# A change to a kernel

A Trainium2 kernel in raw Bass. Each change is traced through the code before it is run; then its result is given, and at the end why.

## The inputs

From the reference program:

~~~python
kernel_name = 'mk_vit_tower_d2_tok_img256_r4_b7e58d'
~~~

The reference program's inputs, by name, type and shape:

~~~text
x: float32 [8, 3, 128, 128]
L0_tok_Wp: float32 [768, 64]
L0_tok_bp: float32 [64]
L0_tok_W1: float32 [2, 64]
L0_tok_b1: float32 [64]
L0_tok_W2: float32 [64, 64]
L0_tok_b2: float32 [64]
L0_attn_gamma: float32 [64]
L0_attn_beta: float32 [64]
L0_attn_Wq: float32 [64, 256]
L0_attn_Wk: float32 [64, 256]
L0_attn_Wv: float32 [64, 256]
L0_attn_Wg: float32 [64, 256]
L0_attn_bg: float32 [256]
L0_attn_Wo: float32 [256, 64]
L0_attn_bo: float32 [64]
L0_ffn_Wr: float32 [64, 64]
L0_ffn_br: float32 [64]
L0_ffn_W1: float32 [64, 64, 128]
L0_ffn_b1: float32 [64, 128]
L0_ffn_W2: float32 [64, 128, 64]
L0_ffn_b2: float32 [64, 64]
L1_attn_W1: float32 [64, 64]
L1_attn_W2: float32 [64, 64]
L1_attn_bias: float32 [64]
L1_attn_memory_weights: float32 [41, 64]
L1_ffn_route_id: int32 [64]
L1_ffn_Wi: float32 [128, 64]
L1_ffn_bi: float32 [128]
L1_ffn_Wr: float32 [2, 16, 128, 128]
L1_ffn_br: float32 [2, 16, 128]
L1_ffn_Ws: float32 [2, 1, 128, 128]
L1_ffn_bs: float32 [2, 1, 128]
L1_ffn_Wo: float32 [64, 128]
L1_ffn_bo: float32 [64]
~~~

## The kernel

This version passes the check below. Parts that the changes do not touch are left out, as marked.

~~~python
from contextlib import ExitStack
import concourse.bass as bass
from concourse import mybir
F32 = mybir.dt.float32
F32R = mybir.dt.float32r
BF16 = mybir.dt.bfloat16
I32 = mybir.dt.int32
U32 = mybir.dt.uint32
ALU = mybir.AluOpType
ACT = mybir.ActivationFunctionType
AX = mybir.AxisListType
P = 128
B, CH, IMG, PATCH = 8, 3, 128, 16
NP = IMG // PATCH
T = NP * NP
N = B * T
J = N // P
TJ = T // J
D = 64
HEADS, HC = 8, 32
E, HID = 64, 128
TAPS = 40
PAIRS = TAPS // 2 + 1
NL, NE = 2, 16
EPS = 1e-5
SCALE = 1.0 / (HC ** 0.5) / (T ** 0.5)
POS = dict(grid=(3, N), pos_w1=(3, D))
EARLY = dict(ident=(P, P), fold=(P, D), pos_w2=(D + 2, D), gamma=(P, 1), beta=(P, 1),
             bg=(P, HEADS), expert_no=(P, E), off_head=(D, D), part_no=(P, 1), bo_row=(P, D))
LATE = dict(route=(P, T), wr=(D + 1, E), b1_t=(HID, E), b2e=(E, D), w2c=(P, D), mw_t=(P, PAIRS + 1), w1c=(D, D),
            bias_row=(P, D), wi_t=(D, HID), bi=(HID, 1), bs=(HID, NL), ws=(HID, NL * HID), br=(NE, NL * HID),
            wo2_t=(HID, D), bo2_row=(P, D))
KB = CH * PATCH * PATCH // P
Z_BANKS = (0, 2, 5, 7)
Y_BANKS = (3, 6, 4, 1)
QUAD = len(Z_BANKS)
RING = 6
LEAD = 4
# ... lines 39 to 55 stand in the diff
CHUNK = GROUPS // J
PITCH = 40
# ... lines 58 to 65 stand in the diff
            return ctx.enter_context(nc.sbuf_tensor(name, shape, dt))
        def sem(name):
            return ctx.enter_context(nc.semaphore(name))
        banks = ctx.enter_context(nc.psum_tensor("banks", [P, 8, 512], F32))
        bank = [banks[:, i, :] for i in range(8)]
        gates_dram = nc.dram_tensor("gates_dram", (E, N), F32, kind="Internal")
# ... lines 72 to 82 stand in the diff
        grid = part(pos_table, POS, "grid")
        pos_w1 = part(pos_table, POS, "pos_w1")
        pos_w2 = part(early, EARLY, "pos_w2")
        gamma = part(early, EARLY, "gamma")
        beta = part(early, EARLY, "beta")
# ... lines 88 to 91 left out
        bo_row = part(early, EARLY, "bo_row")
# ... lines 93 to 95 left out
        b2e = part(late, LATE, "b2e")
        w2c = part(late, LATE, "w2c")
# ... lines 98 to 108 stand in the diff
        patches = wide[:, 0:KB * N].rearrange("p (k n) -> p k n", k=KB)
        wp = sb("wp", [P, KB, D])
        zeros = sb("zeros", [P, N], BF16)
        pos_hid = sb("pos_hid", [D + 2, N])
        room = sb("room", [P, 5 * TJ * D])
        emb_half = room[:, 9 * N:10 * N]
        h0b = sb("h0b", [P, J, D])
        h1 = sb("h1", [P, J, D])
        h2b = sb("h2b", [P, J, D])
        h3b = sb("h3b", [P, J, D])
        h4 = sb("h4", [P, J, D])
        stats = sb("stats", [P, J, 6])
        mean_var = sb("mean_var", [P, J, 2])
        std = sb("std", [P, J])
        rstd = sb("rstd", [P, J])
        eps = sb("eps", [P, 2])
        table_turn = sb("table_turn", [P, 2])
        centred = sb("centred", [P, J, D])
        xn = sb("xn", [P, J, D])
        mn_t = sb("mn_t", [P, 2, P])
# ... lines 129 to 145 left out
        x2_one = sb("x2_one", [D + 1, N])
        x2_two = sb("x2_two", [P, N])
        w1_two = sb("w1_two", [P, E // 2, HID])
        hb = sb("hb", [HID, HELD, N])
        w2e = sb("w2e", [HID, E, D])
# ... lines 151 to 157 left out
        chosen = sb("chosen", [P, 2, J, E])
        comb = sb("comb", [P, J, E])
        gates_sb = room[:, 0:RING * N].rearrange("p (i n) -> p i n", i=RING)
        c_t = room[0:D, 9 * N:10 * N]
        prod = wide[:, 5 * N:7 * N].rearrange("p (i n) -> p i n", i=2)
        half = sb("half", [P, N])
        mw_rel = sb("mw_rel", [P, PAIRS])
# ... lines 165 to 176 stand in the diff
        spaced_two = sb("spaced_two", [HID, GROUPS * PITCH])
        spaced = (wide[:, 0:GROUPS * PITCH], spaced_two[:, :])
        w_own = sb("w_own", [HID, OWN, NL, HID])
        w_room = room[:, 6 * N:9 * N].rearrange("p (g l o) -> p g l o", l=NL, o=HID)
        w_qkvg_old = w_qkvg[:, :, :, :].rearrange("p m h d -> p (m h d)").rearrange("p (g l o) -> p g l o", l=NL, o=HID)
# ... lines 182 to 188 stand in the diff
        dma_routed_sp = [sem(f"dma_routed_sp{c}") for c in range(J)]
        dma_w1 = [sem(f"dma_w1_{k}") for k in range(4)]
        zeroed = sem("zeroed")
        pool_step = sem("pool_step")
        dve_step = sem("dve_step")
        pos_made = sem("pos_made")
# ... lines 195 to 206 stand in the diff
        vt_made = sem("vt_made")
        vt_act = sem("vt_act")
# ... lines 209 to 214 left out
        att_turned = sem("att_turned")
        att_t_ready = sem("att_t_ready")
        o_made = sem("o_made")
        o_gated = sem("o_gated")
        h1_made = sem("h1_made")
# ... lines 220 to 225 stand in the diff
        bias_kept = sem("bias_kept")
        logit_made = sem("logit_made")
        table_step = sem("table_step")
# ... lines 229 to 236 stand in the diff
        out_made = sem("out_made")
        prod_ready = sem("prod_ready")
        acc_ready = sem("acc_ready")
        logits_read = sem("logits_read")
        t3_made = sem("t3_made")
        x3_turned = sem("x3_turned")
# ... lines 243 to 248 stand in the diff
        conv_kept = sem("conv_kept")
# ... lines 250 to 258 stand in the diff
        h4_ready = sem("h4_ready")
        h_kept = sem("h_kept")
        h1_kept = sem("h1_kept")
# ... lines 262 to 266 left out
        def groups(l, first, count):
            return spaced[l][:, first * PITCH:(first + count) * PITCH].rearrange("p (g c) -> p g c", c=PITCH)[:, :, 0:NP]
        def window(l, g):
# ... lines 270 to 276 stand in the diff
            return sum(1 for k in DVE_RELUS if k < n)
        by_expert = I["wr_t"].rearrange("h (l e) o -> h l e o", l=NL)
# ... lines 279 to 315 left out
        def _(pool):
            steps = [0]
            def kept(ins):
                steps[0] += 1
                ins.then_inc(pool_step, 1)
                pool.wait_ge(pool_step, steps[0])
            filled = [0]
            def fill(tile, value):
                filled[0] += 1
                nc.gpsimd.memset(tile, value).then_inc(zeroed, 1)
                pool.wait_ge(zeroed, filled[0])
            fill(zeros[:, :], 0.0)
            fill(pos_hid[D:D + 2, :], 1.0)
            fill(eps[:, 0:1], EPS)
# ... lines 330 to 335 stand in the diff
            pool.wait_ge(c_kept, 1)
            kept(nc.gpsimd.tensor_tensor(mw_rel[:, :], mw_t[:, 0:PAIRS], mw_t[:, PAIRS:PAIRS + 1].to_broadcast([P, PAIRS]), ALU.subtract))
            kept(nc.gpsimd.tensor_tensor(wc[:, :, :], mw_rel[:, 0:PE_PAIRS].unsqueeze(2).to_broadcast([P, PE_PAIRS, D]),
                                         w2c.unsqueeze(1).to_broadcast([P, PE_PAIRS, D]), ALU.mult))
            kept(nc.gpsimd.tensor_copy(wc[0:D, 0, :], w1c))
# ... lines 341 to 347 stand in the diff
            pool.wait_ge(proj_made, 2 * 4)
            pool.wait_ge(o_made, 2)
            pool.wait_ge(h1_made, 1)
            for k, g in enumerate(range(OWN, GROUPS)):
                pool.wait_ge(prod_ready, min(LATE_PACE[0] + k * LATE_PACE[1] // LATE_PACE[2], E // 2 + 1))
                fetch_routed(pool, dma_routed, g)
        @block.scalar
        def _(act):
            A = nc.scalar.activation
            def root(n, scale, which):
                act.wait_ge(var_ready, J * (n + 1))
                A(std[:, :], mean_var[:, :, 1], ACT.Sqrt, bias=eps[:, which:which + 1], scale=scale).then_inc(std_ready, 1)
# ... lines 360 to 376 stand in the diff
                  bank[QKV_BANKS[2 * m]][:, :].rearrange("p (h l b) -> p h l b", h=4, b=B), ACT.Copy).then_inc(proj_act, 1)
            act.wait_ge(sm_bias_ready, 1)
# ... lines 379 to 400 stand in the diff
                if s == GATE_STEP:
                    act.wait_ge(gap_ready, 1)
                    A(gap_exp[:, :], gap[:, :], ACT.Exp).then_inc(gap_exp_ready, 1)
# ... lines 404 to 406 left out
                A(hb[:, s % HELD, :], bank[Z_BANKS[s % QUAD]][:, :], ACT.Relu, bias=b1_t[:, expert_of(s):expert_of(s) + 1]).then_inc(h_relu, 1)
            act.wait_ge(table_step, 3)
            load_table(ACT.Sqrt, 0)
            root(2, 1.0, 0)
# ... lines 411 to 433 stand in the diff
                  bank[HID_BANKS[c]][:, 0:P].rearrange("p (y b x) -> p y b x", b=B, x=NP), ACT.Relu,
                  bias=bs[:, NL - 1:NL]).then_inc(ffn_relu, 1)
        @block.vector
        def _(dve):
            V = nc.vector
            steps = [0]
            def count(ins):
                steps[0] += 1
                ins.then_inc(dve_step, 1)
            def settle():
                dve.wait_ge(dve_step, steps[0])
# ... lines 445 to 470 stand in the diff
                              bank[QKV_BANKS[2 * m + 1]][:, :].rearrange("p (h l b) -> p h l b", h=4, b=B)).then_inc(proj_dve, 1)
# ... lines 472 to 474 left out
            V.tensor_scalar(sm_bias[:, :], sm_max[:, :], -SCALE, None, ALU.mult).then_inc(sm_bias_ready, 1)
# ... lines 476 to 481 left out
            V.tensor_scalar(att_t[:, :], bank[ATT_BANK][:, D:2 * D], 0.5, None, ALU.mult).then_inc(att_t_ready, 1)
            dve.wait_ge(g_half, HEADS)
            for k in range(4):
                dve.wait_ge(o_made, k // 2 + 1)
                ls = slice(4 * k, 4 * k + 4)
# ... lines 487 to 498 stand in the diff
            settle()
            V.tensor_tensor(gap[:, :], top8[:, :, 1], top8[:, :, 0], ALU.subtract).then_inc(gap_ready, 1)
            for j in range(J):
                V.max_index(top_i[:, j, :], top8[:, j, :], bank[Y_BANKS[TURN_PAIR]][:, j * E:(j + 1) * E]).then_inc(logits_read, 1)
# ... lines 503 to 511 left out
            V.tensor_tensor(comb[:, :, :], chosen[:, 0, :, :], chosen[:, 1, :, :], ALU.add).then_inc(comb_ready, 1)
            dve.wait_ge(c_turned, 1)
# ... lines 514 to 520 stand in the diff
            for n in DVE_RELUS:
                dve.wait_ge(h_made, n // 2 + 1)
                if n >= HELD:
# ... lines 524 to 529 stand in the diff
                dve.wait_ge(dma_gates[u], (i // RING + 1) * 32)
                if i >= 2:
                    dve.wait_ge(acc_ready, i - 1)
                V.tensor_tensor(prod[:, i % 2, :], bank[Y_BANKS[i % QUAD]][:, :], gates_sb[:, u, :], ALU.mult).then_inc(prod_ready, 1)
# ... lines 534 to 555 stand in the diff
                rows, lag, r = P if i < PAIRS - 1 else D, 2 * i * B, i % 2
                sums = x_taps[0:rows, r, lag:N]
                if i < PE_PAIRS + 2:
                    V.tensor_scalar(sums, xp[0:rows, 0:N - lag], mw_rel[0:rows, i:i + 1], None, ALU.mult).then_inc(taps_ready, 1)
                else:
# ... lines 561 to 569 stand in the diff
                    dve.wait_ge(token_made, J * l + c + 1)
                    V.tensor_tensor(ffn_t[:, c, :], bank[TOKEN_BANKS[c]][:, 0:HID], bias_t[:, l, c, :], ALU.add).then_inc(token_kept, 1)
            for c in range(J):
                dve.wait_ge(t5_made, c + 1)
                V.tensor_tensor(h4[:, c, :], bank[TOKEN_BANKS[c]][:, 0:D], h3b[:, c, :], ALU.add).then_inc(h4_ready, 1)
        @block.tensor
        def _(pe):
            mm = nc.tensor.matmul
# ... lines 578 to 617 stand in the diff
                        last = mm(bank[banks_of[h // 4]][q * D:(q + 1) * D, (h % 4) * P:(h % 4 + 1) * P],
                                  w_qkvg[:, m, h, :], mn_t[:, q, :], start=True, stop=True)
                    if h % 4 == 3:
                        last.then_inc(proj_made, 1)
# ... lines 622 to 628 stand in the diff
            pe.wait_ge(proj_dve, 2)
            for l in range(TJ):
                last = mm(bank[ATT_BANK][0:D, 0:D], q4[:, l, :, :].rearrange("p h b -> p (h b)"),
# ... lines 632 to 648 left out
            for c in range(2):
# ... lines 650 to 654 left out
                for k in range(4):
                    for r in range(2):
                        dst = bank[O_BANKS[2 * c + r]][:, 0:4 * D].rearrange("p (h l b) -> p h l b", h=HEADS, b=B)[:, :, k, :]
# ... lines 658 to 665 stand in the diff
            pe.wait_ge(dma["wo"], 16 * J)
            pe.wait_ge(o_gated, 4)
            for h in range(HEADS):
                for j in range(J):
                    rows = slice(j * HC, (j + 1) * HC)
                    last = mm(bank[WO_BANK + j][:, 0:D], o4[rows, h, :, :].rearrange("p l b -> p (l b)"), wo_rows[rows, h, :],
# ... lines 672 to 683 stand in the diff
                    pe.wait_ge(h_relu_dve, relus_by_dve(n))
            def first_layer(q):
                for i in (2 * q, 2 * q + 1):
                    if i % 8 == 0:
                        pe.wait_ge(dma_w1[i // 8], 32)
                    if q >= 1:
                        hidden_ready(2 * i - QUAD + 2)
                    for r in range(2):
                        rows = slice(r * D, (r + 1) * D)
                        last = mm(bank[Z_BANKS[(2 * i + r) % QUAD]][:, :], w1_two[rows, i, :], x2_two[rows, :], start=True, stop=True)
                    last.then_inc(h_made, 1)
# ... lines 695 to 713 left out
            for j in range(J):
# ... lines 715 to 787 stand in the diff
                        pe.wait_ge(dma_routed[c], 16 * (CHUNK - by_sp))
                    if by_sp:
                        pe.wait_ge(dma_routed_sp[c], 16 * by_sp)
                for k in range(4):
                    for t in range(4):
                        g = CHUNK * c + 4 * t + k
                        last = mm(bank[TOKEN_BANKS[c]][32 * t:32 * t + 32, 0:HID], window(l, g), routed_weights(g)[:, l, :], start=(k == 0), stop=(k == 3))
                last.then_inc(token_made, 1)
            def shared(n):
# ... lines 797 to 805 stand in the diff
                    turn_back(n - 2)
# ... lines 807 to 816 stand in the diff
    import numpy as np
    wide = np.zeros((height, sum(c for _, c in names.values())), np.float32)
    at = 0
# ... lines 820 to 831 left out
    last = np.float32(NP - 1)
# ... lines 833 to 862 left out
    qkvg = np.zeros((2, D, 4, HEADS, 2, HC), np.float32)
# ... lines 864 to 866 left out
    wo = np.zeros((J, HC, HEADS, J, D), np.float32)
    for j in range(J):
        wo[j, :, :, j, :] = w["L0_attn_Wo"].reshape(HEADS, HC, D).transpose(1, 0, 2)
    patches = x.reshape(B, CH, NP, PATCH, NP, PATCH).transpose(1, 3, 5, 2, 4, 0).reshape(KB, P, N)
    return dict(
        pos=table(POS, c, 3), early=table(EARLY, c), late=table(LATE, c),
        patches=patches.transpose(1, 0, 2), wp=w["L0_tok_Wp"].reshape(KB, P, D).transpose(1, 0, 2),
        qkvg=qkvg.reshape(P, 4, HEADS, D), wo_diag=wo.reshape(P, HEADS, J * D),
# ... lines 875 to 892 left out
~~~

## The check

Each version is built for the chip and then run in the instruction-level simulator with its race detector on. The run must end, and the outputs must be finite and agree with the reference within bounds. A version can fail by a data race, a semaphore race, a deadlock, NaN or inf, wrong values, a read of memory that it has not written, or a refusal by the build. The simulator fills memory that was never written with NaN and refuses most reads of bytes that still belong to an earlier tile. The race detector takes semaphore waits and drains, with what follows from them, as order. Queue order serves between TensorE's matmuls and transposes, except in the row-tile case below; on another engine it does not order a compute instruction's write after an earlier compute instruction's read, whatever the distance. It also counts as data races, when nothing orders them, two engines on one PSUM bank and 32-partition quadrant, reads included; two matmuls from different row tiles of one tiling mode into one bank and quadrant; and two Pool instructions in which different Q7 cores both read or both write the same 16 partitions, the cores being counted from each operand's start partition. A wait on an engine's compute instruction covers its earlier compute instructions. Most reads of SBUF or PSUM bytes last written under another tensor's name are refused, padding included.

## Change 1, to the kernel above

~~~diff
--- before.py
+++ after.py
@@ -39,17 +39,21 @@
 HELD = QUAD * LEAD
 QUAD_AFTER = (5, 7, 10, 12, 15, 18, 20, 23, 25, 28)
 DVE_RELUS = (13, 15, 17, 19)
-SUM_BANK = Z_BANKS[0]
+SUM_BANKS = (0, 2)
 TURN_PAIR = 3
-PE_PAIRS = 11
+PE_PAIRS = 10
 HALVES = (slice(0, N // 2), slice(N // 2, N))
-X2_BANKS, X3_BANKS, X4_BANKS = (6, 7), (1, 4), (5, 6)
+EMB_BANKS, POS_BANK, X1_BANKS = (0, 1), 6, (6, 7)
+X2_BANKS, X3_BANKS, X4_BANKS = (6, 7), (1, 4), (4, 5)
 O_BANKS = (6, 7, 1, 0)
 QKV_BANKS = (0, 1, 6, 7, 4, 5)
 ATT_BANK = 3
 VT_BANKS = (4, 5)
 WO_BANK = 2
 BR_BANKS = (6, 7)
+TOK_BANKS, TAP_BANK, T4_BANKS = (2, 4), 3, (0, 2)
+B2_BANK = Y_BANKS[TURN_PAIR]
+WI_AT = sum(LATE[n][1] for n in list(LATE)[:list(LATE).index("wi_t")])
 TOKEN_BANKS = (1, 2, 3, 7)
 HID_BANKS = (4, 0, 5, 6)
 GROUPS = N // NP
@@ -58,8 +62,8 @@
 LATE_PACE = (3, 3, 2)
 OWN, POOL_FIRST = 43, 25
 GATE_STEP = 4
-WARM = dict(start=9, embedding=3, norm_0=9, turned_0=4, att_turned=1, norm_1=6,
-            turned_1=4, norm_2=1, turned_2=2, filter=1, norm_3=2, turned_3=1)
+WARM = dict(wait=6, patches=3, norm_0=6, turned_0=2, att_turned=1, norm_1=8,
+            turned_1=2, norm_2=2, turned_2=2, norm_3=2, turned_3=1)
 def build_tower(nc, I, out):
     with ExitStack() as ctx:
         def sb(name, shape, dt=F32):
@@ -72,11 +76,11 @@
         pos_table = sb("pos_table", [3, N + D])
         early = sb("early", [P, sum(c for _, c in EARLY.values())])
         late = sb("late", [P, sum(c for _, c in LATE.values())])
-        def part(tile, table, name):
+        def part(tile, table, name, height=None):
             at = 0
             for n, (rows, cols) in table.items():
                 if n == name:
-                    return tile[0:rows, at:at + cols]
+                    return tile[0:height or rows, at:at + cols]
                 at += cols
         ident = part(early, EARLY, "ident")
         fold = part(early, EARLY, "fold")
@@ -98,11 +102,11 @@
         mw_t = part(late, LATE, "mw_t")
         w1c = part(late, LATE, "w1c")
         bias_row = part(late, LATE, "bias_row")
-        wi_t = part(late, LATE, "wi_t")
+        wi_two = part(late, LATE, "wi_t", P)
         bi = part(late, LATE, "bi")
         bs = part(late, LATE, "bs")
         ws = part(late, LATE, "ws")
-        br = part(late, LATE, "br").rearrange("e (l o) -> e l o", l=NL)
+        br = part(late, LATE, "br", P).rearrange("e (l o) -> e l o", l=NL)
         wo2_t = part(late, LATE, "wo2_t")
         bo2_row = part(late, LATE, "bo2_row")
         wide = sb("wide", [P, 8 * N])
@@ -165,12 +169,14 @@
         wc = sb("wc", [P, PE_PAIRS, D])
         x_taps = prod
         w_total = sb("w_total", [D, D])
+        total_rep = wide[0:D, 7 * N:7 * N + P].rearrange("p (l b) -> p l b", b=B)
+        x_once = wide[0:D, 7 * N + P:7 * N + P + T]
         xp = sb("xp", [P, B + N])
         total = sb("total", [D, B])
         route_f = sb("route_f", [P, NP, B])
-        mask_t = sb("mask_t", [NE, N])
+        mask_t = sb("mask_t", [P, N])
         ws_t = sb("ws_t", [HID, NL, HID])
-        x4_t = room[0:D, 9 * N:10 * N]
+        x4_t = room[:, 9 * N:9 * N + N // 2]
         bias_t = room[:, 0:2 * N].rearrange("p (l c o) -> p l c o", l=NL, c=J)
         ffn_t = room[:, 2 * N:3 * N].rearrange("p (c o) -> p c o", c=J)
         ffn_out = room[:, 3 * N:4 * N]
@@ -182,7 +188,7 @@
         w_wo_old = wo_rows[:, :, :].rearrange("p h d -> p (h d)").rearrange("p (g l o) -> p g l o", l=NL, o=HID)
         w_mn_old = mn_t[:, :, :].unsqueeze(1)
         w_gexp_old = gexp[:, :, :, :].rearrange("p h l b -> p (h l b)").rearrange("p (g l o) -> p g l o", l=NL, o=HID)
-        dma = {n: sem("dma_" + n) for n in ("pos", "early", "late", "wp", "qkvg", "wo", "w2e", "gates_out", "out")}
+        dma = {n: sem("dma_" + n) for n in ("pos", "early", "late", "wp", "qkvg", "wo", "w2e", "wi", "gates_out", "out")}
         dma_x = [sem(f"dma_x{k}") for k in range(KB // 2)]
         dma_gates = [sem(f"dma_gates{u}") for u in range(RING)]
         dma_routed = [sem(f"dma_routed{c}") for c in range(J)]
@@ -195,12 +201,14 @@
         pos_relu = sem("pos_relu")
         emb_made = sem("emb_made")
         emb_kept = sem("emb_kept")
+        emb_kept_dve = sem("emb_kept_dve")
         tok_made = sem("tok_made")
         var_ready = sem("var_ready")
         std_ready = sem("std_ready")
         x_norm = sem("x_norm")
         x1_turned = sem("x1_turned")
         mn_a = sem("mn_a")
+        mn_dve = sem("mn_dve")
         proj_made = sem("proj_made")
         proj_act = sem("proj_act")
         score_made = sem("score_made")
@@ -220,6 +228,7 @@
         x2_turned = sem("x2_turned")
         x2_kept = sem("x2_kept")
         x2_copied = sem("x2_copied")
+        x2_copied_dve = sem("x2_copied_dve")
         ws_kept = sem("ws_kept")
         spaced_clear = sem("spaced_clear")
         bias_made = sem("bias_made")
@@ -229,8 +238,10 @@
         gap_ready = sem("gap_ready")
         gap_exp_ready = sem("gap_exp_ready")
         comb_ready = sem("comb_ready")
+        b2_made = sem("b2_made")
         c_turned = sem("c_turned")
         c_kept = sem("c_kept")
+        b2_kept = sem("b2_kept")
         h_made = sem("h_made")
         h_relu = sem("h_relu")
         h_relu_dve = sem("h_relu_dve")
@@ -243,6 +254,7 @@
         xp_top = sem("xp_top")
         xp_low = sem("xp_low")
         total_ready = sem("total_ready")
+        total_kept = sem("total_kept")
         wc_ready = sem("wc_ready")
         taps_ready = sem("taps_ready")
         conv_made = sem("conv_made")
@@ -250,9 +262,11 @@
         t4_made = sem("t4_made")
         x4_turned = sem("x4_turned")
         x4_kept = sem("x4_kept")
+        x4_kept_dve = sem("x4_kept_dve")
         mask_ready = sem("mask_ready")
         ffn_made = sem("ffn_made")
         ffn_relu = sem("ffn_relu")
+        ffn_relu_dve = sem("ffn_relu_dve")
         token_made = sem("token_made")
         token_kept = sem("token_kept")
         t5_made = sem("t5_made")
@@ -270,7 +284,12 @@
             first = g * PITCH - g % 4 * NP
             return spaced[l][:, first:first + 32]
         def over(first):
-            return banks[:, first:first + J, 0:D]
+            return banks[:, first:first + J, 0:D].rearrange("p (s j) d -> p s j d", s=2)
+        def pairs(two):
+            a, b = two
+            return banks[:, a:b + 1:b - a, 0:2 * D].rearrange("p s (j d) -> p s j d", d=D)
+        def by_two(tile):
+            return tile[:, :, :].rearrange("p (s j) d -> p s j d", s=2)
         def expert_of(n):
             return n % 2 * E // 2 + n // 2
         def relus_by_dve(n):
@@ -330,6 +349,7 @@
             fill(eps[:, 1:2], EPS * EPS)
             fill(x2_one[D:D + 1, :], 1.0)
             fill(xp[D:P, 0:B], 0.0)
+            fill(mask_t[:, :], 0.0)
             pool.wait_ge(dma["late"], 16)
             for g in range(POOL_FIRST):
                 fetch_routed(pool, dma_routed, g)
@@ -341,7 +361,7 @@
             nc.gpsimd.tensor_tensor(w_total[:, :], mw_t[0:D, PAIRS:PAIRS + 1].to_broadcast([D, D]), w2c[0:D],
                                     ALU.mult).then_inc(wc_ready, 1)
             pool.wait_ge(wc_ready, 1)
-            pool.wait_ge(emb_made, 1)
+            pool.wait_ge(emb_made, 2)
             for l in range(NL):
                 nc.gpsimd.memset(spaced[l], 0.0).then_inc(spaced_clear, 1)
             pool.wait_ge(spaced_clear, NL)
@@ -360,17 +380,17 @@
             def load_table(func, k):
                 A(table_turn[:, k:k + 1], eps[:, 0:1], func).then_inc(table_step, 1)
             act.dma_start(pos_table[:, :], I["pos"]).then_inc(dma["pos"], 16)
-            act.wait_ge(zeroed, 6)
+            act.wait_ge(zeroed, 4)
             load_table(ACT.Sqrt, 0)
             act.wait_ge(pos_made, 1)
-            A(pos_hid[0:D, :], bank[3][0:D, :], ACT.Relu).then_inc(pos_relu, 1)
+            A(pos_hid[0:D, :].rearrange("p (t b) -> p t b", b=B), bank[POS_BANK][0:D, 0:T].unsqueeze(2).to_broadcast([D, T, B]),
+              ACT.Relu).then_inc(pos_relu, 1)
             act.wait_ge(emb_made, 1)
-            for cols in HALVES:
-                A(emb_half[:, cols], bank[0][:, cols], ACT.Copy).then_inc(emb_kept, 1)
+            A(emb_half[:, HALVES[0]], bank[EMB_BANKS[0]][:, HALVES[0]], ACT.Copy).then_inc(emb_kept, 1)
             root(0, 1.0 + EPS, 1)
             load_table(ACT.Exp, 1)
             act.wait_ge(x1_turned, 1)
-            A(mn_t[:, :, :].rearrange("p q n -> p (q n)"), bank[ATT_BANK][:, 0:2 * P], ACT.Identity, bias=beta, scale=gamma).then_inc(mn_a, 1)
+            A(mn_t[:, 0, :], bank[X1_BANKS[0]][:, 0:P], ACT.Identity, bias=beta, scale=gamma).then_inc(mn_a, 1)
             for m, dst in enumerate((q4, k4, v4)):
                 act.wait_ge(proj_made, 1 + 2 * m)
                 A(dst[:, :, 0:4, :].rearrange("p l h b -> p h l b"),
@@ -379,22 +399,20 @@
             A(sm_exp[:, :], sm[:, :], ACT.Exp, bias=sm_bias[:, 0:1], scale=SCALE, accum_out=sm_sum[:, 0:1]).then_inc(sm_exp_ready, 1)
             act.wait_ge(vt_made, 1)
             A(vt[:, 0:4, :].rearrange("p l c -> p (l c)"), bank[VT_BANKS[0]][:, :], ACT.Copy).then_inc(vt_act, 1)
-            act.wait_ge(x_norm, 1)
+            act.wait_ge(x_norm, 2)
             for h in range(HEADS):
                 act.wait_ge(proj_made, 7 + h // 4)
                 A(gexp[:, h, :, :].rearrange("p l b -> p (l b)"), bank[O_BANKS[2 + h // 4]][:, (h % 4) * P:(h % 4 + 1) * P], ACT.Tanh,
                   bias=half_bg[:, h:h + 1], scale=0.5).then_inc(g_half, 1)
             act.wait_ge(table_step, 1)
             load_table(ACT.Sqrt, 0)
+            act.wait_ge(dma["late"], 16)
+            act.dma_start(wi_two[D:P, :], I["late"][0:D, WI_AT:WI_AT + HID]).then_inc(dma["wi"], 16)
             root(1, 1.0, 0)
             act.wait_ge(table_step, 2)
             load_table(ACT.Exp, 1)
-            act.wait_ge(x_norm, 2)
-            A(h1[:, :, :], over(WO_BANK), ACT.Copy).then_inc(h1_kept, 1)
-            for k, cols in enumerate(HALVES):
-                act.wait_ge(x2_turned, k + 1)
-                A(x2_two[:, cols], bank[X2_BANKS[k]][:, HALVES[0]], ACT.Copy).then_inc(x2_copied, 1)
-            act.wait_ge(dma["late"], 16)
+            act.wait_ge(x2_turned, 2)
+            A(x2_two[:, HALVES[1]], bank[X2_BANKS[1]][:, HALVES[0]], ACT.Copy).then_inc(x2_copied, 1)
             for s in range(E):
                 if s in DVE_RELUS:
                     continue
@@ -411,23 +429,31 @@
             for k, cols in enumerate(HALVES):
                 act.wait_ge(x3_turned, k + 1)
                 A(xp[0:D, cols], bank[X3_BANKS[k]][0:D, HALVES[0]], ACT.Copy).then_inc(xp_top, 1)
-            for l in range(NL):
+            act.wait_ge(xp_top, 2)
+            for b in range(B):
+                A(x_once[:, :], xp[0:D, b:N:B], ACT.Copy, accum_out=total[:, b:b + 1]).then_inc(total_ready, 1)
+            act.wait_ge(total_ready, B)
+            A(total_rep[:, :, :], total[:, :].unsqueeze(1).to_broadcast([D, TJ, B]), ACT.Copy).then_inc(total_kept, 1)
+            def keep_bias(l):
                 act.wait_ge(bias_made, l + 1)
                 A(bias_t[:, l, :, :].rearrange("p c o -> p (c o)"), bank[BR_BANKS[l]][:, :], ACT.Copy).then_inc(bias_kept, 1)
+            keep_bias(0)
             act.wait_ge(conv_made, 1)
             for cols in HALVES:
-                A(half[:, cols], bank[2][:, cols], ACT.Copy).then_inc(conv_kept, 1)
+                A(half[:, cols], bank[TAP_BANK][:, cols], ACT.Copy).then_inc(conv_kept, 1)
             root(3, 1.0, 0)
-            for k, cols in enumerate(HALVES):
-                act.wait_ge(x4_turned, k + 1)
-                A(x4_t[:, cols].rearrange("p (y b x) -> p y b x", b=B, x=NP),
-                  bank[X4_BANKS[k]][0:D, HALVES[0]].rearrange("p (y x b) -> p y b x", b=B, x=NP), ACT.Copy).then_inc(x4_kept, 1)
+            keep_bias(1)
+            act.wait_ge(x4_turned, 1)
+            A(x4_t[:, 0:P].rearrange("p (y b x) -> p y b x", b=B, x=NP),
+              bank[X4_BANKS[0]][:, P:2 * P].rearrange("p (y x b) -> p y b x", b=B, x=NP), ACT.Copy).then_inc(x4_kept, 1)
             act.wait_ge(spaced_clear, NL)
-            for l in range(NL):
-                for c in range(J):
-                    act.wait_ge(ffn_made, J * l + c + 1)
-                    A(groups(l, CHUNK * c, CHUNK), bank[HID_BANKS[c]][:, 0:P].rearrange("p (g x) -> p g x", x=NP), ACT.Relu,
-                      bias=bi[:, 0:1] if l == 0 else bs[:, l - 1:l]).then_inc(ffn_relu, 1)
+            for n in range(NL * J):
+                l, c = n // J, n % J
+                if l == 0 and c % 2 == 1:
+                    continue
+                act.wait_ge(ffn_made, n + 1)
+                A(groups(l, CHUNK * c, CHUNK), bank[HID_BANKS[c]][:, 0:P].rearrange("p (g x) -> p g x", x=NP), ACT.Relu,
+                  bias=bi[:, 0:1] if l == 0 else bs[:, l - 1:l]).then_inc(ffn_relu, 1)
             for c in range(J):
                 act.wait_ge(ffn_made, J * NL + c + 1)
                 A(ffn_out[:, c * P:(c + 1) * P].rearrange("p (y x b) -> p y b x", b=B, x=NP),
@@ -445,26 +471,31 @@
             def kept(ins):
                 count(ins)
                 settle()
-            def res(b):
-                return bank[b][:, 0:J * D].rearrange("p (j d) -> p j d", j=J)
             def keep(n, src, bias, dst):
-                V.tensor_tensor(dst[:, :, :], src, bias.unsqueeze(1).to_broadcast([P, J, D]), ALU.add).then_inc(h_kept, 1)
-            def layer_norm(n, src, dst):
+                V.tensor_tensor(by_two(dst), src, bias.unsqueeze(1).unsqueeze(1).to_broadcast([P, 2, 2, D]), ALU.add).then_inc(h_kept, 1)
+            def layer_norm(n, src, made, steps_of):
                 for j in range(J):
-                    count(V.bn_stats(stats[:, j, :], src[:, j, :]))
+                    if j % 2 == 0:
+                        dve.wait_ge(made, steps_of[j // 2])
+                    count(V.bn_stats(stats[:, j, :], src[:, j // 2, j % 2, :]))
                 settle()
                 for j in range(J):
                     V.bn_aggr(mean_var[:, j, :], stats[:, j, :]).then_inc(var_ready, 1)
                 dve.wait_ge(var_ready, J * (n + 1))
-                kept(V.tensor_tensor(centred[:, :, :], src, mean_var[:, :, 0:1].to_broadcast([P, J, D]), ALU.subtract))
+                kept(V.tensor_tensor(by_two(centred), src, by_two(mean_var)[:, :, :, 0:1].to_broadcast([P, 2, 2, D]), ALU.subtract))
                 dve.wait_ge(std_ready, n + 1)
                 kept(V.reciprocal(rstd[:, :], std[:, :]))
-                V.tensor_tensor(dst, centred[:, :, :], rstd[:, :].unsqueeze(2).to_broadcast([P, J, D]), ALU.mult).then_inc(x_norm, 1)
+                for s in range(2):
+                    js = slice(2 * s, 2 * s + 2)
+                    V.tensor_tensor(xn[:, js, :], centred[:, js, :], rstd[:, js].unsqueeze(2).to_broadcast([P, 2, D]), ALU.mult).then_inc(x_norm, 1)
             dve.wait_ge(dma["early"], 16)
             kept(V.tensor_scalar(half_bg[:, :], bg, 0.5, None, ALU.mult))
-            dve.wait_ge(tok_made, 1)
-            layer_norm(0, res(2), xn[:, :, :])
-            keep(0, res(2), bo_row, h0b)
+            dve.wait_ge(emb_made, 2)
+            V.tensor_copy(emb_half[:, HALVES[1]], bank[EMB_BANKS[1]][:, HALVES[0]]).then_inc(emb_kept_dve, 1)
+            layer_norm(0, pairs(TOK_BANKS), tok_made, (1, 2))
+            keep(0, pairs(TOK_BANKS), bo_row, h0b)
+            dve.wait_ge(x1_turned, 2)
+            V.tensor_scalar(mn_t[:, 1, :], bank[X1_BANKS[1]][:, 0:P], gamma, beta, ALU.mult, ALU.add).then_inc(mn_dve, 1)
             for m, dst in enumerate((q4, k4, v4)):
                 dve.wait_ge(proj_made, 2 + 2 * m)
                 V.tensor_copy(dst[:, :, 4:8, :].rearrange("p l h b -> p h l b"),
@@ -487,12 +518,15 @@
                 V.scalar_tensor_tensor(o4[:, :, ls, :].rearrange("p h l b -> p h (l b)"), gexp[:, :, ls, :].rearrange("p h l b -> p h (l b)"),
                                        1.0, bank[O_BANKS[k]][:, 0:4 * D].rearrange("p (h c) -> p h c", h=HEADS), ALU.add,
                                        ALU.mult).then_inc(o_gated, 1)
-            dve.wait_ge(h1_made, 1)
-            dve.wait_ge(x1_turned, 1)
-            layer_norm(1, over(WO_BANK), xn[:, :, :])
-            for k, cols in enumerate(HALVES):
-                dve.wait_ge(x2_copied, k + 1)
-                V.tensor_copy(x2_one[0:D, cols], x2_two[0:D, cols]).then_inc(x2_kept, 1)
+            dve.wait_ge(x1_turned, 2)
+            layer_norm(1, over(WO_BANK), h1_made, (1, 1))
+            V.tensor_copy(by_two(h1), over(WO_BANK)).then_inc(h1_kept, 1)
+            dve.wait_ge(x2_turned, 1)
+            V.tensor_copy(x2_two[:, HALVES[0]], bank[X2_BANKS[0]][:, HALVES[0]]).then_inc(x2_copied_dve, 1)
+            dve.wait_ge(x2_copied_dve, 1)
+            V.tensor_copy(x2_one[0:D, HALVES[0]], x2_two[0:D, HALVES[0]]).then_inc(x2_kept, 1)
+            dve.wait_ge(x2_copied, 1)
+            V.tensor_copy(x2_one[0:D, HALVES[1]], x2_two[0:D, HALVES[1]]).then_inc(x2_kept, 1)
             dve.wait_ge(logit_made, 1)
             for j in range(J):
                 count(V.max(top8[:, j, :], bank[Y_BANKS[TURN_PAIR]][:, j * E:(j + 1) * E]))
@@ -514,7 +548,8 @@
             V.tensor_copy(c_t[:, :], bank[Y_BANKS[TURN_PAIR]][0:D, :]).then_inc(c_kept, 1)
             dve.wait_ge(dma["late"], 16)
             kept(V.tensor_copy(route_f[:, :, :], route.rearrange("p (b y) -> p y b", b=B)))
-            V.tensor_scalar(mask_t[:, :].rearrange("p (y b x) -> p y b x", b=B, x=NP),
+            dve.wait_ge(zeroed, 7)
+            V.tensor_scalar(mask_t[0:NE, :].rearrange("p (y b x) -> p y b x", b=B, x=NP),
                             route_f[0:NE, :, :].unsqueeze(3).to_broadcast([NE, NP, B, NP]), part_no, None, ALU.is_equal).then_inc(mask_ready, 1)
             V.tensor_tensor(ws_t[:, :, :], ws.rearrange("p (l o) -> p l o", l=NL), ident.unsqueeze(1).to_broadcast([P, NL, P]),
                             ALU.add).then_inc(ws_kept, 1)
@@ -524,6 +559,10 @@
                     dve.wait_ge(out_made, (n - HELD) // 2 + 1)
                 V.tensor_scalar(hb[:, n % HELD, :], bank[Z_BANKS[n % QUAD]][:, :], b1_t[:, expert_of(n):expert_of(n) + 1], 0.0, ALU.add,
                                 ALU.max).then_inc(h_relu_dve, 1)
+                if n == DVE_RELUS[1]:
+                    dve.wait_ge(b2_made, 1)
+                    V.tensor_tensor(h1[:, :, :].rearrange("p j d -> p (j d)"), h1[:, :, :].rearrange("p j d -> p (j d)"),
+                                    bank[B2_BANK][:, 0:J * D], ALU.add).then_inc(b2_kept, 1)
             for i in range(E // 2 - 1):
                 u = i % RING
                 dve.wait_ge(out_made, i + 1)
@@ -534,22 +573,24 @@
                 dve.wait_ge(prod_ready, i + 1)
                 if i == 0:
                     V.tensor_copy(half[:, :], prod[:, 0, :]).then_inc(acc_ready, 1)
+                elif i < E // 2 - 2:
+                    dve.wait_ge(acc_ready, i)
+                    V.tensor_tensor(half[:, :], half[:, :], prod[:, i % 2, :], ALU.add).then_inc(acc_ready, 1)
                 else:
                     dve.wait_ge(acc_ready, i)
-                    V.tensor_tensor(half[:, :], half[:, :], prod[:, i % 2, :], ALU.add).then_inc(acc_ready, 1)
+                    for cols in HALVES:
+                        V.tensor_tensor(half[:, cols], half[:, cols], prod[:, i % 2, cols], ALU.add).then_inc(acc_ready, 1)
             i, u = E // 2 - 1, (E // 2 - 1) % RING
             dve.wait_ge(out_made, i + 1)
             dve.wait_ge(dma_gates[u], (i // RING + 1) * 32)
             for cols in HALVES:
                 V.tensor_tensor(prod[:, 1, cols], bank[Y_BANKS[i % QUAD]][:, cols], gates_sb[:, u, cols], ALU.mult).then_inc(prod_ready, 1)
-            dve.wait_ge(t3_made, 1)
-            layer_norm(2, res(SUM_BANK), xn[:, :, :])
-            keep(2, res(SUM_BANK), bias_row, h2b)
+            layer_norm(2, pairs(SUM_BANKS), t3_made, (1, 2))
+            keep(2, pairs(SUM_BANKS), bias_row, h2b)
             for k in range(2):
                 dve.wait_ge(x3_turned, k + 1)
                 V.tensor_copy(xp[D:P, B + k * N // 2:B + (k + 1) * N // 2], bank[X3_BANKS[k]][D:P, HALVES[0]]).then_inc(xp_low, 1)
             dve.wait_ge(xp_top, 2)
-            V.tensor_reduce(total[:, :], xp[0:D, 0:N].rearrange("p (t b) -> p b t", b=B), AX.X, ALU.add).then_inc(total_ready, 1)
             dve.wait_ge(wc_ready, 1)
             dve.wait_ge(xp_low, 2)
             for i in range(PE_PAIRS, PAIRS):
@@ -561,9 +602,16 @@
                     dve.wait_ge(taps_ready, i - PE_PAIRS - 1)
                     V.scalar_tensor_tensor(sums, xp[0:rows, 0:N - lag], mw_rel[0:rows, i:i + 1], sums, ALU.mult,
                                            ALU.add).then_inc(taps_ready, 1)
-            dve.wait_ge(t4_made, 1)
-            layer_norm(3, res(3), xn[:, :, :])
-            keep(3, res(3), bo2_row, h3b)
+            layer_norm(3, pairs(T4_BANKS), t4_made, (1, 2))
+            keep(3, pairs(T4_BANKS), bo2_row, h3b)
+            dve.wait_ge(x4_turned, 2)
+            V.tensor_copy(x4_t[:, P:2 * P].rearrange("p (y b x) -> p y b x", b=B, x=NP),
+                          bank[X4_BANKS[1]][:, P:2 * P].rearrange("p (y x b) -> p y b x", b=B, x=NP)).then_inc(x4_kept_dve, 1)
+            dve.wait_ge(spaced_clear, NL)
+            for c in (1, 3):
+                dve.wait_ge(ffn_made, c + 1)
+                V.tensor_scalar(groups(0, CHUNK * c, CHUNK), bank[HID_BANKS[c]][:, 0:P].rearrange("p (g x) -> p g x", x=NP), bi[:, 0:1], 0.0,
+                                ALU.add, ALU.max).then_inc(ffn_relu_dve, 1)
             dve.wait_ge(bias_kept, NL)
             for l in range(NL):
                 for c in range(J):
@@ -578,40 +626,46 @@
             def keep_warm(n, b=5):
                 for _ in range(n):
                     mm(bank[b][:, :], zeros[:, 0:P], zeros[:, :], start=True, stop=True)
-            def turn(banks, made, copies):
+            def turn(n, banks, made, copies):
                 for j in range(J):
+                    if j % 2 == 0:
+                        pe.wait_ge(x_norm, 2 * n + j // 2 + 1)
                     for r in range(copies):
                         last = mm(bank[banks[j // 2]][r * D:(r + 1) * D, j % 2 * P:(j % 2 + 1) * P], xn[:, j, :], ident, start=True, stop=True)
                     if j % 2 == 1:
                         last.then_inc(made, 1)
             pe.wait_ge(zeroed, 1)
-            keep_warm(WARM["start"])
+            keep_warm(WARM["wait"])
+            pe.wait_ge(dma["pos"], 16)
+            mm(bank[POS_BANK][0:D, 0:T], pos_w1, grid.rearrange("p (t b) -> p t b", b=B)[:, :, 0], start=True, stop=True).then_inc(pos_made, 1)
+            keep_warm(WARM["patches"])
             pe.wait_ge(dma["wp"], 16)
-            for k in range(KB):
-                if k == 2:
-                    pe.wait_ge(dma["pos"], 16)
-                    mm(bank[3][0:D, :], pos_w1, grid, start=True, stop=True).then_inc(pos_made, 1)
-                if k % 2 == 0:
-                    pe.wait_ge(dma_x[k // 2], 16)
-                r = k % 2
-                last = mm(bank[0][r * D:(r + 1) * D, :], wp[:, k, :], patches[:, k, :], start=(k < 2), stop=(k >= KB - 2))
-            last.then_inc(emb_made, 1)
+            for k in range(0, KB, 2):
+                pe.wait_ge(dma_x[k // 2], 16)
+                for c, cols in enumerate(HALVES):
+                    for r in range(2):
+                        last = mm(bank[EMB_BANKS[c]][r * D:(r + 1) * D, HALVES[0]], wp[:, k + r, :], patches[:, k + r, cols],
+                                  start=(k == 0), stop=(k == KB - 2))
+                    if k == KB - 2:
+                        last.then_inc(emb_made, 1)
             pe.wait_ge(dma["early"], 16)
             pe.wait_ge(pos_relu, 1)
             pe.wait_ge(zeroed, 2)
-            keep_warm(WARM["embedding"])
             for j in range(J):
-                if j % 2 == 0:
-                    pe.wait_ge(emb_kept, j // 2 + 1)
-                dst = bank[2][:, j * D:(j + 1) * D]
+                dst = bank[TOK_BANKS[j // 2]][:, j % 2 * D:(j % 2 + 1) * D]
                 mm(dst, pos_hid[:, j * P:(j + 1) * P], pos_w2, start=True, stop=False)
+                if j == 0:
+                    pe.wait_ge(emb_kept, 1)
+                elif j == 2:
+                    pe.wait_ge(emb_kept_dve, 1)
                 last = mm(dst, emb_half[:, j * P:(j + 1) * P], fold, start=False, stop=True)
-            last.then_inc(tok_made, 1)
+                if j % 2 == 1:
+                    last.then_inc(tok_made, 1)
             keep_warm(WARM["norm_0"])
-            pe.wait_ge(x_norm, 1)
             for q in range(2):
-                last = nc.tensor.transpose(bank[ATT_BANK][:, q * P:(q + 1) * P], xn[:, 2 * q:2 * q + 2, :].rearrange("p r d -> p (r d)"), ident)
-            last.then_inc(x1_turned, 1)
+                pe.wait_ge(x_norm, q + 1)
+                nc.tensor.transpose(bank[X1_BANKS[q]][:, 0:P], xn[:, 2 * q:2 * q + 2, :].rearrange("p r d -> p (r d)"),
+                                    ident).then_inc(x1_turned, 1)
             def project(m, banks_of):
                 for h in range(HEADS):
                     for q in range(2):
@@ -622,7 +676,9 @@
             keep_warm(WARM["turned_0"], 0)
             pe.wait_ge(dma["qkvg"], 16)
             pe.wait_ge(mn_a, 1)
+            pe.wait_ge(mn_dve, 1)
             project(0, QKV_BANKS[0:2])
+            pe.wait_ge(h_kept, 1)
             project(1, QKV_BANKS[2:4])
             project(2, QKV_BANKS[4:6])
             pe.wait_ge(proj_act, 2)
@@ -658,8 +714,9 @@
                         last = mm(dst, vt[r * D:(r + 1) * D, 4 * c + k, :], att_t[r * D:(r + 1) * D, :].rearrange("p (h b) -> p h b", b=B),
                                   start=True, stop=True)
                 last.then_inc(o_made, 1)
-            def open_with(dst, kept_h):
-                mm(bank[dst][:, 0:J * D], ident, kept_h[:, :, :].rearrange("p j d -> p (j d)"), start=True, stop=False)
+            def open_with(two, kept_h):
+                for s in range(2):
+                    mm(bank[two[s]][:, 0:2 * D], ident, kept_h[:, 2 * s:2 * s + 2, :].rearrange("p j d -> p (j d)"), start=True, stop=False)
             pe.wait_ge(h_kept, 1)
             for j in range(J):
                 mm(bank[WO_BANK + j][:, 0:D], ident, h0b[:, j, :], start=True, stop=False)
@@ -672,12 +729,12 @@
                               start=False, stop=(h == HEADS - 1))
             last.then_inc(h1_made, 1)
             keep_warm(WARM["norm_1"], 1)
-            pe.wait_ge(x_norm, 2)
-            turn(X2_BANKS, x2_turned, 2)
+            turn(1, X2_BANKS, x2_turned, 2)
             pe.wait_ge(dma["late"], 16)
             keep_warm(WARM["turned_1"], 1)
             pe.wait_ge(h1_kept, 1)
-            pe.wait_ge(x2_copied, 2)
+            pe.wait_ge(x2_copied_dve, 1)
+            pe.wait_ge(x2_copied, 1)
             def hidden_ready(n):
                 pe.wait_ge(h_relu, n - relus_by_dve(n))
                 if relus_by_dve(n):
@@ -715,73 +772,86 @@
                 last = nc.tensor.transpose(bank[Y_BANKS[TURN_PAIR]][0:D, j * P:(j + 1) * P], comb[:, j, :], ident)
             last.then_inc(c_turned, 1)
             second_layer(2)
+            first_layer(3)
             pe.wait_ge(c_kept, 1)
+            for j in range(J):
+                last = mm(bank[B2_BANK][:, j * D:(j + 1) * D], c_t[:, j * P:(j + 1) * P], b2e, start=True, stop=True)
+            last.then_inc(b2_made, 1)
+            first_layer(4)
+            first_layer(5)
+            pe.wait_ge(b2_kept, 1)
             second_layer(3)
-            for q in range(3, LEAD + 2):
-                first_layer(q)
             for i in range(4, E // 2):
                 second_layer(i)
                 if i in QUAD_AFTER:
                     first_layer(LEAD + 2 + QUAD_AFTER.index(i))
             hidden_ready(E)
-            open_with(SUM_BANK, h1)
-            for j in range(J):
-                mm(bank[SUM_BANK][:, j * D:(j + 1) * D], c_t[:, j * P:(j + 1) * P], b2e, start=False, stop=False)
-            def fold_rows(dst, src, last_part, made=None, halves=None, before=0):
+            pe.wait_ge(b2_kept, 1)
+            open_with(SUM_BANKS, h1)
+            def fold_rows(two, src, halves, counts, made=None):
                 for j in range(J):
-                    if halves is not None and j % 2 == 0:
-                        pe.wait_ge(halves, before + j // 2 + 1)
-                    last = mm(bank[dst][:, j * D:(j + 1) * D], src[:, j * P:(j + 1) * P], fold, start=False, stop=last_part and j == J - 1)
-                if last_part:
-                    last.then_inc(made, 1)
-            pe.wait_ge(acc_ready, E // 2 - 1)
-            fold_rows(SUM_BANK, half, False)
-            fold_rows(SUM_BANK, prod[:, 1, :], True, t3_made, prod_ready, E // 2 - 1)
-            pe.wait_ge(mask_ready, 1)
-            for l in range(NL):
+                    if j % 2 == 0:
+                        pe.wait_ge(halves, counts[j // 2])
+                    last = mm(bank[two[j // 2]][:, j % 2 * D:(j % 2 + 1) * D], src[:, j * P:(j + 1) * P], fold, start=False, stop=made is not None)
+                    if made is not None and j % 2 == 1:
+                        last.then_inc(made, 1)
+            def bias_rows(l):
                 for c in range(J):
                     last = mm(bank[BR_BANKS[l]][:, c * P:(c + 1) * P], mask_t[:, c * P:(c + 1) * P], br[:, l, :], start=True, stop=True)
                 last.then_inc(bias_made, 1)
+            fold_rows(SUM_BANKS, half, acc_ready, (E // 2 - 1, E // 2))
+            fold_rows(SUM_BANKS, prod[:, 1, :], prod_ready, (E // 2, E // 2 + 1), t3_made)
+            pe.wait_ge(mask_ready, 1)
+            bias_rows(0)
             keep_warm(WARM["norm_2"])
-            pe.wait_ge(x_norm, 3)
-            turn(X3_BANKS, x3_turned, 2)
+            turn(2, X3_BANKS, x3_turned, 2)
             keep_warm(WARM["turned_2"])
             pe.wait_ge(wc_ready, 1)
             pe.wait_ge(xp_top, 2)
             pe.wait_ge(xp_low, 2)
+            pe.wait_ge(h_kept, 2)
             for i in range(PE_PAIRS):
                 r, lag = i % 2, 2 * i * B
                 if i == 1:
-                    pe.wait_ge(total_ready, 1)
-                    mm(bank[2][D:P, :].rearrange("p (t b) -> p t b", b=B), w_total[:, :],
-                       total[:, :].unsqueeze(1).to_broadcast([D, T, B]), start=True, stop=False)
-                mm(bank[2][r * D:(r + 1) * D, lag:N], wc[:, i, :], xp[:, 0:N - lag], start=(i == 0), stop=False)
+                    mm(bank[TAP_BANK][D:P, 0:lag], zeros[:, 0:D], zeros[:, 0:lag], start=True, stop=False)
+                mm(bank[TAP_BANK][r * D:(r + 1) * D, lag:N], wc[:, i, :], xp[:, 0:N - lag], start=(i < 2), stop=False)
             pe.wait_ge(taps_ready, PAIRS - PE_PAIRS)
             for i in (PE_PAIRS, PE_PAIRS + 1):
                 r, lag = i % 2, 2 * i * B
-                last = mm(bank[2][r * D:(r + 1) * D, lag:N], w2c, x_taps[:, r, lag:N], start=False, stop=True)
+                last = mm(bank[TAP_BANK][r * D:(r + 1) * D, lag:N], w2c, x_taps[:, r, lag:N], start=False, stop=True)
             last.then_inc(conv_made, 1)
-            pe.wait_ge(h_kept, 2)
-            open_with(3, h2b)
-            keep_warm(WARM["filter"])
-            fold_rows(3, half, True, t4_made, conv_kept)
-            keep_warm(WARM["norm_3"], 2)
-            pe.wait_ge(x_norm, 4)
-            turn(X4_BANKS, x4_turned, 1)
-            keep_warm(WARM["turned_3"], 2)
-            for c in range(J):
-                if c % 2 == 0:
-                    pe.wait_ge(x4_kept, c // 2 + 1)
-                mm(bank[HID_BANKS[c]][:, 0:P], wi_t, x4_t[:, c * P:(c + 1) * P], start=True, stop=True).then_inc(ffn_made, 1)
+            open_with(T4_BANKS, h2b)
+            pe.wait_ge(total_kept, 1)
+            for s in range(2):
+                mm(bank[T4_BANKS[s]][:, 0:2 * D], total_rep[:, :, :].rearrange("p l b -> p (l b)"), w_total[:, :].unsqueeze(1).to_broadcast([D, 2, D]),
+                   start=False, stop=False)
+            fold_rows(T4_BANKS, half, conv_kept, (1, 2), t4_made)
+            bias_rows(1)
+            keep_warm(WARM["norm_3"], TAP_BANK)
+            pe.wait_ge(dma["wi"], 16)
+            for s in range(2):
+                pe.wait_ge(x_norm, 2 * 3 + s + 1)
+                for r in range(2):
+                    last = mm(bank[X4_BANKS[s]][r * D:(r + 1) * D, P:2 * P], xn[:, 2 * s + r, :], ident, start=True, stop=True)
+                last.then_inc(x4_turned, 1)
+            keep_warm(WARM["turned_3"], TAP_BANK)
+            pe.wait_ge(h_kept, 3)
+            for s in range(2):
+                pe.wait_ge(x4_kept if s == 0 else x4_kept_dve, 1)
+                for r in range(2):
+                    mm(bank[HID_BANKS[2 * s + r]][:, 0:P], wi_two[r * D:(r + 1) * D, :], x4_t[r * D:(r + 1) * D, s * P:(s + 1) * P],
+                       start=True, stop=True).then_inc(ffn_made, 1)
             def turn_back(n):
                 c = n % J
                 pe.wait_ge(token_kept, n + 1)
                 mm(bank[HID_BANKS[c]][:, 0:P], ffn_t[:, c, :], ident, start=False, stop=True).then_inc(ffn_made, 1)
             pe.wait_ge(ws_kept, 1)
-            pe.wait_ge(h_kept, 3)
             def by_group(n):
                 l, c = n // J, n % J
-                pe.wait_ge(ffn_relu, n + 1)
+                if l == 0 and c % 2 == 1:
+                    pe.wait_ge(ffn_relu_dve, c // 2 + 1)
+                else:
+                    pe.wait_ge(ffn_relu, c // 2 + 1 if l == 0 else n - J // 2 + 1)
                 if l == 0:
                     by_sp = sum(1 for g in range(POOL_FIRST, OWN) if g // CHUNK == c)
                     if by_sp < CHUNK:
@@ -797,9 +867,9 @@
                 l, c = n // J, n % J
                 mm(bank[HID_BANKS[c]][:, 0:P], ws_t[:, l, :], groups(l, CHUNK * c, CHUNK), start=True, stop=False)
             def project_out(c):
-                pe.wait_ge(ffn_relu, NL * J + c + 1)
+                pe.wait_ge(ffn_relu, NL * J - J // 2 + c + 1)
                 mm(bank[TOKEN_BANKS[c]][:, 0:D], ffn_out[:, c * P:(c + 1) * P], wo2_t, start=True, stop=True).then_inc(t5_made, 1)
-            for n in range(0, NL * J, 2):
+            for n in range(0, NL * J - 2, 2):
                 by_group(n)
                 by_group(n + 1)
                 if n >= 2:
@@ -807,10 +877,17 @@
                     turn_back(n - 1)
                 shared(n)
                 shared(n + 1)
-            turn_back(NL * J - 2)
+            n = NL * J - 2
+            by_group(n)
+            turn_back(n - 2)
+            turn_back(n - 1)
+            shared(n)
+            shared(n + 1)
+            by_group(n + 1)
+            turn_back(n)
             project_out(0)
             project_out(1)
-            turn_back(NL * J - 1)
+            turn_back(n + 1)
             project_out(2)
             project_out(3)
 def table(names, rows, height=P):
~~~

### Trace

1. Hunks in order.
- Constants: SUM_BANKS (0,2), PE_PAIRS 10, EMB/POS/X1/X4/TOK/TAP/T4/B2 banks, WARM.
- `part` gains a height; `wi_two` and `br` become 128 rows high.
- New views `total_rep` and `x_once` in `wide` at 7N; `mask_t` 128 rows; `x4_t` 128 x 256.
- New semaphores: wi, emb_kept_dve, mn_dve, x2_copied_dve, b2_made, b2_kept, total_kept, x4_kept_dve, ffn_relu_dve.
- Pool: seventh fill (`mask_t`), emb_made 2.
- Scalar: zeroed 4, position broadcast, half copies, wi DMA, totals by accum_out, biases split, relus for layer 0 on even chunks only.
- Vector: norms over bank pairs, x_norm twice per norm, h1 copy, b2 add, split last accumulation, relus for chunks 1 and 3.
- Tensor: embedding in banks 0/1, b2 product early in bank 1, filter in bank 3, sums in 0/2, X4 by column tiles, HID by row tiles, last loop trip rewritten.

2. Start. Fills count zeros 1, pos_hid 2, eps 3 and 4, x2_one 5, xp 6, mask_t 7. Scalar reads only eps, so `act.wait_ge(zeroed, 4)` suffices for it. The ones row of x2_one needs fill 5 before TensorE reads it. That read stands in left-out lines, so it stays undecided. `dve.wait_ge(zeroed, 7)` covers mask_t and xp.

3. Embedding. Banks 0 and 1 each take one column half, with start at k=0 in separate quadrants, so no group clears another. Bank 6 holds positions at [0:64, 0:64]; PE passes `pos_relu` before bank 6 is reused for X1. Token banks 2 and 4 give tok_made 1 and 2, matching `(1, 2)`.

4. Norm counts. x_norm is 2, 4, 6, 8 after norms 0 to 3, and `turn` waits for 2n+1 and 2n+2. Could root(1) overwrite std too early? Scalar waits x_norm 2 first. Root(2) follows x2_turned 2, which rests on x_norm 4; root(3) follows x3_turned. xn and centred are protected by x1_turned 2, x2_turned with x2_copied, and x3_turned 2. Banks 2 and 4 are free before project(2), by `pe.wait_ge(h_kept, 1)`.

5. Hidden steps and the b2 wait: could they deadlock? DVE relu 15 needs h_made 8, and first_layer(3) gives 8 before the c_kept wait. That layer needs only hidden_ready(10) and (12), with no DVE relu. PE then issues b2, and layers 4 and 5 need DVE relus 13 and 15, then 17 and 19. DVE can proceed past b2_made; relus 17 and 19 ask out_made 1 and 2, already supplied. b2_kept then opens bank 1 to second_layer(3). No cycle.

6. Accumulation. acc_ready: i=0 gives 1, i=29 gives 30, i=30 gives 31 and 32. PE waits (31, 32). prod_ready is 31 after the loop, then 32 and 33, and PE waits (32, 33). Both agree.

7. Biases. Rows 16 to 127 of mask_t are Pool zeros, and the same rows of br come from `table`, which starts from `np.zeros` at height P. wi_two rows 64 to 127 are written by a DMA issued after `dma["late"]`; PE waits wi 16.

8. Totals on Scalar. Eight activations write the same `x_once` bytes with no wait between them:
`A(x_once[:, :], xp[0:D, b:N:B], ACT.Copy, accum_out=total[:, b:b + 1])`. Nobody reads x_once. Is write after write on one engine ordered? The check names only a write after a read. The kernel itself waits on `table_step` before rewriting `table_turn`, which is also never read visibly. This is a suspicion of a race, left open. `total` itself is waited for with total_ready B.

9. Filter. i=1 clears columns 0:16 of partitions 64 to 127 with zeros, then starts at lag 16; bits are cleared and data stays. Vector taps i=10 and 11 initialise the two x_taps halves, and i=12 waits taps_ready 1. The total product uses p mod 8 as the batch, as tokens are laid out.

10. X4 and HID. HID banks are 4, 0, 5, 6. Bank 0 took a K=64 product from row tile 0 (total_rep) and now takes row tile 64 for r=1. Between them stands `pe.wait_ge(h_kept, 3)`, which follows t4_made, so they are ordered. x4_kept and x4_kept_dve free banks 4 and 5.

11. Relu counts. Scalar skips n=1 and 3, so n=0, 2, 4, 5, 6, 7 give ffn_relu 1 to 6. by_group waits n-1 for n≥4: 3, 4, 5, 6. project_out waits 7 to 10. All agree.

12. Final loop, by hand. The range is 0, 2, 4. At n=4: by_group(4), by_group(5), turn_back(2), turn_back(3), shared(4), shared(5). ffn_made is now 8, so Scalar may run relus 6 and 7, which read HID banks 5 and 6 and write groups(1, 32..47) and groups(1, 48..63).
Then n=6: by_group(6) waits ffn_relu 5, which is relu 6. turn_back(4) waits token_kept 5, and turn_back(5) waits token_kept 6. shared(6) is covered. Then comes `shared(n + 1)`, that is shared(7):
`mm(bank[HID_BANKS[c]][:, 0:P], ws_t[:, l, :], groups(l, CHUNK * c, CHUNK), start=True, stop=False)` with c=3, l=1.
It reads groups(1, 48..63) and overwrites bank 6. Their other user is relu 7 on Scalar, signalling ffn_relu 6. PE waits for 6 only in by_group(7), which the diff places after shared(7).

13. Could another wait cover relu 7? token_kept 6 comes from DVE after token_made 6, from by_group(5), which rested on ffn_relu 4. DVE waits only on token_made and bias_kept there. The DMA waits of by_group concern l=0. The highest ffn_relu PE has passed is 5. So shared(7) has no order with Scalar's write of the spaced tile, nor with its read of bank 6. The Trainium skill's PSUM page also makes two engines in one bank and quadrant a collision unless separated by a semaphore.

14. In the earlier form both by_group calls preceded both shared calls, so the wait was in place; the rewritten tail loses it. The spaced tile was cleared by Pool, so the early read would not meet unwritten bytes.

15. Weighing: the unordered pair shared(7) against relu 7 exists on every schedule, with both an SBUF read-after-write and a PSUM bank conflict. The x_once rewrites may be reported sooner, under the same heading. No deadlock, shape or count fault was found in the printed lines. The forecast is a data race.

Verdict before the run: it fails with a data race (chance of passing: 4 in 100).

### Result

The version failed with a data race.

~~~text
RaceCondition: Single-core race (core 0)
READ(x2_one) without proper synchronization with prior op WRITE(x2_one) which is Pool instruction #9, but this READ is only synchronized with Pool instructions through #8.
Prior Instruction I-431 :  PL Memset wait:S[zeroed]>=4 out=[dt.float32@x2_one_set+32768:[[512, 1], [1, 512]]] mode=Const constant=1065353216  update:S[zeroed]++1
Current Instruction I-2090 :  PE Matmult wait:S[x2_kept]>=2 out=[dt.float32@banks_set+512:[[4096, 128], [1, 64]]] in=[dt.float32@late_set+64:[[1241, 65], [1, 64]], dt.float32@x2_one_set:[[512, 65], [1, 128]]] start_tensor_calc=True stop_tensor_calc=True tile_size=(128, 128) tile_position=(0, 0) 
~~~

## Trying a fix

TensorE reads x2_one, 65 rows with the ones row last, without order after the Pool memset of 1.0 (bits 1065353216) that waits for zeroed 4. That memset is fill 5. The old `act.wait_ge(zeroed, 6)` passed this order on through Scalar; the change made it 4. The read's x2_kept 2 proves only rows 0:D, and `dve.wait_ge(zeroed, 7)` comes after those copies. TensorE itself must wait for zeroed 5, which spares Scalar's start. Two further gaps in the change need mending. shared(7) reads chunk 3 and overwrites bank 6 before by_group(7) waits for relu 7's ffn_relu 6, so by_group(7) must precede it. The eight totals rewrite x_once unwaited; whether the detector objects is open, but `table_turn` rewrites are waited for, so each total should wait for the previous one.

~~~diff
--- before.py
+++ after.py
@@ -432,4 +432,6 @@
             act.wait_ge(xp_top, 2)
             for b in range(B):
+                if b:
+                    act.wait_ge(total_ready, b)
                 A(x_once[:, :], xp[0:D, b:N:B], ACT.Copy, accum_out=total[:, b:b + 1]).then_inc(total_ready, 1)
             act.wait_ge(total_ready, B)
@@ -734,4 +736,5 @@
             keep_warm(WARM["turned_1"], 1)
             pe.wait_ge(h1_kept, 1)
+            pe.wait_ge(zeroed, 5)
             pe.wait_ge(x2_copied_dve, 1)
             pe.wait_ge(x2_copied, 1)
@@ -883,6 +886,6 @@
             turn_back(n - 1)
             shared(n)
+            by_group(n + 1)
             shared(n + 1)
-            by_group(n + 1)
             turn_back(n)
             project_out(0)
~~~

Zeroed 5 orders the ones row before every later TensorE read, and Pool reaches it without help from TensorE. ffn_relu 6 needs only ffn_made 8, given by turn_back(3), so moving by_group(7) ahead adds no cycle and changes no count. The waits on total_ready 1 to 7 follow Scalar's own increments. The remaining risk is a second race or a value fault behind this early stop, perhaps involving left-out lines. Chance of passing: 77 in 100.

The patched version stopped with an error in the simulator.

~~~text
RuntimeError: I-2394: start=False matmul into banks outside an open accumulation group in that PSUM bank (none started, already stopped, or the data belongs to another group): missing start=True?
~~~

### A second try, on top of the first

The first try's race is gone from the report; this is another fault that the early stop hid. The message names I-2394, a start=False matmul, but no operands, so its place is likely rather than certain: a few hundred instructions after the logits' I-2090 fits `fold_rows` into SUM_BANKS. `open_with` opens one group over columns 0:2D of each bank. The changed fold has `stop=made is not None`, so with t3_made the even j already stops it, and the odd j follows with start=False into a stopped group. The old form stopped once, at j == J - 1. The T4_BANKS fold repeats the slip. Stop must stand at each bank's last j, `j % 2 == 1`. In the filter, the zeros product over columns 0:16 also stays unstopped while i=1 opens anew, so it should close its own group.

~~~diff
--- before.py
+++ after.py
@@ -796,5 +796,6 @@
                     if j % 2 == 0:
                         pe.wait_ge(halves, counts[j // 2])
-                    last = mm(bank[two[j // 2]][:, j % 2 * D:(j % 2 + 1) * D], src[:, j * P:(j + 1) * P], fold, start=False, stop=made is not None)
+                    last = mm(bank[two[j // 2]][:, j % 2 * D:(j % 2 + 1) * D], src[:, j * P:(j + 1) * P], fold, start=False,
+                              stop=made is not None and j % 2 == 1)
                     if made is not None and j % 2 == 1:
                         last.then_inc(made, 1)
@@ -817,5 +818,5 @@
                 r, lag = i % 2, 2 * i * B
                 if i == 1:
-                    mm(bank[TAP_BANK][D:P, 0:lag], zeros[:, 0:D], zeros[:, 0:lag], start=True, stop=False)
+                    mm(bank[TAP_BANK][D:P, 0:lag], zeros[:, 0:D], zeros[:, 0:lag], start=True, stop=True)
                 mm(bank[TAP_BANK][r * D:(r + 1) * D, lag:N], wc[:, i, :], xp[:, 0:N - lag], start=(i < 2), stop=False)
             pe.wait_ge(taps_ready, PAIRS - PE_PAIRS)
~~~

Each residual bank now keeps its group open through both column halves and stops it once, before t3_made or t4_made is raised. The zeros product is a finished group in columns that no later tap of that half touches. Arithmetic, counts and waits stay as they were. What may remain is that I-2394 is another matmul, perhaps in the filter, or that a later stage, not yet reached, hides one more race. Chance of passing: 72 in 100.

The patched version passed the check.

The pass confirms that nothing the check reports is left; it was not run on a chip. The wait for zeroed 5 cures the reported race. The `stop` edits set the groups' marks right but alter nothing on trn2. Moving by_group(7) gives up the new tail's early shared(7), and the totals now run one by one. No hunk was tested alone, so which edit cleared I-2394 is unproven, and its distance from I-2090 was estimated across left-out lines. "But no operands" is false: the message names `banks`.

## Why change 1 failed

The check's rule decides the first fault: semaphore waits and what follows from them count as order. Before the change Scalar's wait for six fills stood ahead of the activation that raises `pos_relu`, and TensorE waits for `pos_relu`, so it inherited the ones row.

The second rule is the simulator's message: in this kernel a start=False matmul needs a group that is open in its bank. The Trainium skill's page on PSUM says that the last-matmul flag has no observable effect on hardware, so misplaced stops change no sum on a chip.

The same skill calls unsynchronised access to one memory a real hazard, so a chip has no order for the ones row either. The fill is issued very early and read much later, so actual harm is unlikely, and this was not run.

The trace in hindsight. The outcome, a data race, was forecast by another cause. Steps 12 and 13 decided it with `shared(n + 1)`, where TensorE had passed only ffn_relu 5. That missing order is real by the printed code, but the run stopped earlier and does not show it. The patched version closes it by placing by_group(7) first.

Step 2 touched the true pair and left it "undecided" because the read is in left-out lines. It justified the new wait by Scalar's reads alone and never followed the order that Scalar had passed to TensorE through `pos_relu`. Step 15 ranked other pairs first.

No step followed the start and stop flags of `fold_rows` through the two columns of a bank. Step 8's `x_once` doubt stays unsettled: the patched version adds waits, and no run tested it without them.

To carry over. When a change lowers a semaphore wait on one engine, check not only that engine's own reads but every engine that inherited the old count through a later semaphore, here `pos_relu`. When it splits one accumulation group over two banks, recount where each group starts and stops.
